# A change to a kernel

A Trainium2 kernel in raw Bass. Each change is traced through the code before it is run; then its result is given, and at the end why.

## The inputs

From the reference program:

~~~python
kernel_name = 'mk_early_fusion_d1_tok_img1024_r4_a8685e'
~~~

The reference program's inputs, by name, type and shape:

~~~text
x: float32 [8, 256, 64, 2]
txt: float32 [8, 512, 256]
L0_tok_log_dt: float32 [256]
L0_tok_inv_A_real: float32 [256, 64]
L0_tok_A_imag: float32 [256, 64]
L0_tok_B_ri: float32 [256, 64, 2]
L0_attn_Wq: float32 [256, 1024]
L0_attn_Wk: float32 [256, 256]
L0_attn_Wv: float32 [256, 256]
L0_attn_Wo: float32 [1024, 256]
L0_ffn_Wr: float32 [256, 8]
L0_ffn_br: float32 [8]
L0_ffn_W1: float32 [8, 256, 512]
L0_ffn_b1: float32 [8, 512]
L0_ffn_W2: float32 [8, 512, 256]
L0_ffn_b2: float32 [8, 256]
~~~

## The kernel

This version passes the check below. Parts that the changes do not touch are left out, as marked.

~~~python
import math
from contextlib import ExitStack
import numpy as np
import concourse.bass as bass
from concourse import mybir
P = 128
NB, SEQ, D = 8, 768, 256
IMG, TXT = 256, 512
NS = 64
HEADS, KV, DH = 16, 4, 64
GH = HEADS // KV
TT = SEQ // P
IT = IMG // P
KC = D // P
TOK = NB * SEQ
NE, FF, TOPK = 8, 512, 2
# ... lines 17 to 24 stand in the diff
F32 = mybir.dt.float32
F32R = mybir.dt.float32r
I32 = mybir.dt.int32
U32 = mybir.dt.uint32
ALU = mybir.AluOpType
ACT = mybir.ActivationFunctionType
AX = mybir.AxisListType
def hold(eng, sem, value):
    eng.wait_ge(sem, value)
    eng.nop(nofuse=True)
class Tally:
    def __init__(self, eng, sem, base=0):
        self.eng, self.sem, self.base, self.n = eng, sem, base, 0
    def mark(self, ins):
        self.n += 1
        ins.then_inc(self.sem, 1)
        return self.n
    def link(self, ins):
        self.eng.wait_ge(self.sem, self.base + self.mark(ins))
def vandermonde(nc, sem, io, ident, img_d):
    AN, BN = 4, 64
    GM = NB * AN
    HH = IMG // P
# ... lines 48 to 50 left out
    with ExitStack() as ctx:
        def sb(name, shape, dt=F32):
            return ctx.enter_context(nc.sbuf_tensor(name, shape, dt))
        logdt, dt = sb("logdt", [P, HH]), sb("dt", [P, HH])
        inva, aim = sb("inva", [P, HH, NS]), sb("aim", [P, HH, NS])
        bri = sb("bri", [P, HH, NS, 2])
# ... lines 57 to 61 left out
        b2 = sb("b2", [P, HH, NS, 2])
# ... lines 63 to 69 left out
        kt = sb("kt", [P, HH * 32, BN])
# ... lines 71 to 77 left out
        with nc.Block() as block:
            @block.sync
            def _(sp):
                sp.dma_start(logdt[:], io["log_dt"].rearrange("(a p) -> p a", p=P), allow_slow_non_contiguous=True).then_inc(loaded_a, 16)
                sp.dma_start(inva[:], io["inv_A_real"].rearrange("(a p) n -> p a n", p=P)).then_inc(loaded_a, 16)
                sp.dma_start(aim[:], io["A_imag"].rearrange("(a p) n -> p a n", p=P)).then_inc(loaded_a, 16)
                sp.dma_start(bri[:], io["B_ri"].rearrange("(a p) n r -> p a n r", p=P)).then_inc(loaded_a, 16)
                for c in range(NB):
                    sp.dma_start(cnat[:, c], io["x"][c].rearrange("(a p) n r -> p a n r", p=P)).then_inc(loaded_c, 16)
                out = img_d.rearrange("c (q j) (a b) -> j c a q b", j=4, a=AN)
                for hh in range(HH):
                    sp.wait_ge(bank_out, 4 * (hh + 1))
                    for j in range(4):
                        for c in range(NB):
                            sp.dma_start(out[j, c][:, hh * 32:hh * 32 + 32, :],
                                         kt[32 * j + AN * c:32 * j + AN * (c + 1), hh * 32:hh * 32 + 32, :]).then_inc(stored, 16)
                sp.wait_ge(stored, 16 * HH * 4 * NB)
            @block.gpsimd
            def _(pool):
                pool.memset(ident[:], 0.0).then_inc(id_ready, 1)
# ... lines 98 to 101 left out
            def _(act):
                act.wait_ge(loaded_a, 64)
                act.activation(nat[0][:], inva[:].rearrange("p a n -> p (a n)"), ACT.Exp).then_inc(exp_done, 1)
                for q in range(4):
                    act.wait_ge(tr_c, q + 1)
                    act.activation(ct[:].rearrange("p c r h -> p (c r h)")[:, 512 * q:512 * q + 512], ps[:, 1 + q], ACT.Copy).then_inc(ct_ready, 1)
                for q in range(8):
                    act.wait_ge(bank_full, q + 1)
                    act.activation(kt[:, 8 * q:8 * q + 8, :], ps[:, q].rearrange("p (q b) -> p q b", b=BN), ACT.Copy).then_inc(bank_out, 1)
            @block.tensor
            def _(pe):
# ... lines 113 to 125 left out
                for q in range(8):
                    if q in (1, 2, 3, 4):
                        pe.wait_ge(ct_ready, q)
                    lo = NS * (q // 4)
# ... lines 130 to 138 left out
            def _(v):
# ... lines 140 to 213 left out
def norm_in(nc, sem, io, ident, img_d, xnT_d):
    with ExitStack() as ctx:
        def sb(name, shape, dt=F32):
            return ctx.enter_context(nc.sbuf_tensor(name, shape, dt))
# ... lines 218 to 222 left out
        xn = sb("n_xn", [P, 2, TT, D])
# ... lines 224 to 230 left out
        LINKS = 2 * TT + 5
        with nc.Block() as block:
            @block.sync
            def _(sp):
                def load(b, q):
                    sp.dma_start(x[:, q, 0:IT, :], img_d[b].rearrange("(t p) d -> p t d", p=P)).then_inc(x_in[q], 16)
                    sp.dma_start(x[:, q, IT:TT, :], io["txt"][b].rearrange("(t p) d -> p t d", p=P)).then_inc(x_in[q], 16)
# ... lines 238 to 245 left out
            def _(v):
                with v.Fori(0, NB // 2) as k:
                    for q in range(2):
# ... lines 249 to 257 left out
                        v.wait_ge(dve, t.base + t.n)
                        v.tensor_scalar(ve[:], mv[:, :, 1], EPS, None, ALU.add).then_inc(var_ready, 1)
# ... lines 260 to 271 left out
            def _(pe):
# ... lines 273 to 285 left out
            def _(act):
                act.nop().then_inc(ps_free, 2)
                with act.Fori(0, NB // 2) as k:
                    for q in range(2):
# ... lines 290 to 293 left out
                        for n in range(3):
# ... lines 295 to 298 left out
                            out = act.activation(xt[:, q].rearrange("p c s -> p (c s)")[:, 512 * n:512 * n + 512], ps[:, q, n], ACT.Copy)
# ... lines 300 to 303 left out
                        act.dma_start(xnT_d[b], xt[:, q]).then_inc(stored[q], 16)
                for q in range(2):
                    act.wait_ge(stored[q], 16 * (NB // 2) + 16)
def attention(nc, sem, io, ident, xnT_d, oT_d):
    LAG = 3
    STEPS = GH * TT
    HALF = SEQ // 2
    CT = HALF // P
    GRP = 2 * CT
# ... lines 313 to 336 stand in the diff
        oT = sb("a_oT", [P, 2, HALF])
        S = ctx.enter_context(nc.psum_tensor("ps_s", [P, 2, 2, 512], F32))
# ... lines 339 to 348 stand in the diff
        def wait(eng, s, value):
# ... lines 350 to 364 stand in the diff
            return (s // GRP) % 2, (s % GRP) // 2, s % 2, s // GRP // 2
# ... lines 366 to 419 stand in the diff
                            last = pe.matmul(S[:, s % 2, r, 0:HALF], qT[:, par, 2 * hp + j, HALF * c + P * t:HALF * c + P * t + P],
                                             kT[:, par, w, HALF * r:HALF * r + HALF], start=(w == 0), stop=(w == 1))
                    last.then_inc(scores_ready, 1)
                def turn_probs(i, s):
                    pe.wait_ge(norm_ready, i * STEPS + s + 1)
                    for half in range(2):
                        wait(pe, probT_ready, (i * STEPS + s) * 2 - 1 + half)
                        for n in range(CT):
                            kt = CT * half + n
# ... lines 429 to 434 stand in the diff
                    for j in range(2):
                        last = pe.matmul(O[DH * j:DH * j + DH, 0:HALF], val[:, (par + (g < 0)) % 2, kt, :], probT[:, g % 2, kt, j, :],
                                         start=(kt == 0), stop=(kt == TT - 1))
                    if kt == TT - 1:
                        last.then_inc(pv_done, 1)
                def back(i, par, s):
                    if real(i, s - LAG) and s - LAG < STEPS:
                        turn_probs(i, s - LAG)
# ... lines 443 to 476 stand in the diff
                    act.activation(prob[:, s % RING, :].rearrange("p (r k) -> p r k", r=2), S[:, s % 2, :, 0:HALF], ACT.Exp,
                                   bias=nmax[:, s % RING:s % RING + 1], scale=1.0,
                                   accum_out=rsum[:, s % RING:s % RING + 1]).then_inc(exp_ready, 1)
                def copy_probT(i, s):
                    hp, t, j, c = where(s)
                    g = s // GRP
                    if s % GRP == 0:
                        wait(act, pv_done, i * NG + g - 1)
                    for half in range(2):
                        act.wait_ge(t_done, (i * STEPS + s) * 2 + half + 1)
                        act.activation(probT[:, g % 2, CT * half:CT * half + CT, j, P * t:P * t + P],
                                       T[:, half, 0:HALF].rearrange("p (k q) -> p k q", k=CT), ACT.Copy).then_inc(probT_ready, 1)
                def copy_o(i, g):
                    act.wait_ge(pv_done, i * NG + g + 1)
                    wait(act, o_stored[g % 2], (i * (NG // 2) + g // 2) * 16)
                    act.activation(oT[:, g % 2, :], O[:, 0:HALF], ACT.Copy).then_inc(o_out, 1)
                def store_o(i, g):
                    act.wait_ge(o_out, i * NG + g + 1)
                    it, gg = (i, g) if g >= 0 else (i - 1, g + NG)
                    act.dma_start(oT_d[it][:, gg % 2, HALF * (gg // 2):HALF * (gg // 2) + HALF], oT[:, g % 2, :]).then_inc(o_stored[g % 2], 16)
                def back(i, s):
                    g, k = (s - LAG - 2 * GRP) // GRP, (s - LAG - 2 * GRP) % GRP
                    if k == 0 and real(i, g):
                        copy_o(i, g)
                    n = s - LAG
                    if real(i, n) and n < STEPS:
# ... lines 503 to 514 stand in the diff
                    for s in range(STEPS, STEPS + LAG + GRP + 2):
# ... lines 516 to 523 stand in the diff
                with pool.Fori(0, NIT * STEPS // RING) as k:
                    for s in range(RING):
                        hold(pool, inv_ready, k * RING + s + 1)
# ... lines 527 to 590 stand in the diff
    with ExitStack() as ctx:
        def sb(name, shape, dt=F32):
            return ctx.enter_context(nc.sbuf_tensor(name, shape, dt))
        wo = sb("r_wo", [P, KV * 2, D])
        wr, br = sb("r_wr", [P, KC, NE]), sb("r_br", [P, NE])
        below, ones = sb("r_below", [P, P]), sb("r_ones", [P, P])
        eight = sb("r_eight", [P, NE])
        oT = sb("r_oT", [P, 3, KV, 2, P])
        st, mv = sb("r_st", [P, TT, 6]), sb("r_mv", [P, TT, 2])
        ve, sd, y, y2, rstd = (sb(f"r_s{n}", [P, TT]) for n in range(5))
        xn = sb("r_xn", [P, 2, TT, D])
        xT = sb("r_xT", [P, KC, SEQ])
# ... lines 603 to 616 left out
        w_in, const = sem("r_w_in"), sem("r_const")
# ... lines 618 to 628 left out
        def loop(iteration, drain, eng):
            iteration(0, 0)
            with eng.Fori(0, (NB - 2) // 2) as k:
                iteration(k * 2 + 1, 1)
                iteration(k * 2 + 2, 0)
            iteration(NB - 1, 1)
            drain()
        first = lambda b: isinstance(b, int) and b == 0
        with nc.Block() as block:
            @block.sync
            def _(sp):
                sp.dma_start(wo[:], io["Wo"].rearrange("(k p) n -> p k n", p=P)).then_inc(w_in, 16)
                sp.dma_start(wr[:], io["Wr"].rearrange("(k p) n -> p k n", p=P)).then_inc(w_in, 16)
                sp.dma_start(br[:], io["br"].unsqueeze(0).to_broadcast([P, NE])).then_inc(w_in, 16)
                oT_b = oT_d.rearrange("(b g) p h s -> b p g h s", g=KV)
                sp.nop().then_inc(oT_free, 3)
                def load(b):
                    for t in range(TT):
                        sp.wait_ge(oT_free, b * TT + t + 1)
                        for g in range(KV):
                            sp.dma_start(oT[:, t % 3, g], oT_b[b][:, g, :, P * t:P * t + P]).then_inc(oT_in[t % 3], 16)
                load(0)
                sp.dma_start(w1[:], io["W1"].rearrange("e (c p) f -> p e c f", p=P)).then_inc(weights_in, 16)
                load(1)
                sp.dma_start(b1[:], io["b1"].unsqueeze(0).to_broadcast([P, NE, FF])).then_inc(weights_in, 16)
                load(2)
                sp.dma_start(w2[:], io["W2"].rearrange("e (c p) f -> p e c f", p=P)).then_inc(weights_in, 16)
                load(3)
                sp.dma_start(b2[:], io["b2"].unsqueeze(0).to_broadcast([P, NE, D])).then_inc(weights_in, 16)
# ... lines 658 to 668 left out
            def _(pool):
# ... lines 670 to 673 left out
                pool.iota(eight[:], [[1, NE]], base=0, channel_multiplier=0, allow_small_or_imprecise_dtypes=True).then_inc(const, 1)
                pool.iota(base[:], [[STRIDE, NE]], base=0, channel_multiplier=0, allow_small_or_imprecise_dtypes=True).then_inc(const, 1)
                pool.iota(tile_no[:], [[1, NT]], base=0, channel_multiplier=0, allow_small_or_imprecise_dtypes=True).then_inc(const, 1)
                pool.memset(zeros[:], 0.0).then_inc(const, 1)
                pool.nop().then_inc(xn_free, 2)
                with pool.Fori(0, NB // 2) as k:
                    for q in range(2):
                        hold(pool, idx_ready, k * 2 + q + 2)
                        for t in range(TT):
                            for e in range(TOPK):
                                pool.indirect_dma_start(out=xs_d, out_offset=bass.IndirectOffsetOnAxis(ap=idx[:, q, e, t:t + 1], axis=0),
                                                        in_=xn[:, q, t, :], in_offset=None).then_inc(scattered[q], 16)
# ... lines 686 to 688 left out
            def _(pe):
                def project(b, t):
                    pe.wait_ge(oT_in[t % 3], b * (TT // 3 * KV * 16) + (t // 3 + 1) * KV * 16)
                    pe.wait_ge(h1_ready, b * TT + t + 1)
                    for c in range(KV * 2):
                        last = pe.matmul(A[:, t % 3, 0:D], oT[:, t % 3, c // 2, c % 2, :], wo[:, c, :], start=(c == 0), stop=(c == KV * 2 - 1))
                    last.then_inc(oT_free, 1)
# ... lines 696 to 715 left out
                def iteration(b, q):
                    for t in range(TT):
                        project(b, t)
                        if not first(b) and t == TURN_AT:
                            turn(b - 1, 1 - q)
                        if not first(b) and t == LOGITS_AT:
                            logits(b - 1)
                    if not first(b):
                        counts(b - 1)
# ... lines 725 to 732 left out
            def _(act):
# ... lines 734 to 743 left out
                def load(b, q):
                    act.dma_start(h1[:, b, 0:IT, :], img_d[b].rearrange("(t p) d -> p t d", p=P)).then_inc(h_in[q], 16)
                    act.dma_start(h1[:, b, IT:TT, :], io["txt"][b].rearrange("(t p) d -> p t d", p=P)).then_inc(h_in[q], 16)
                def iteration(b, q):
                    if not first(b):
                        turned(b - 1)
                        if not isinstance(b, int):
                            load(b + 1, 1 - q)
                        exp_gap(b - 1)
                    root(b)
# ... lines 754 to 760 left out
            def _(v):
                def add(b, q, t):
# ... lines 763 to 830 left out
                def iteration(b, q):
                    for t in range(TT + 1):
                        add(b, q, t)
                        if not first(b) and t == LOGITS_AT:
                            choose(b - 1)
                    norm(b, q)
                    if not first(b):
                        place(b - 1, 1 - q)
# ... lines 839 to 853 left out
    last = sb("t_last", [P, 1])
    jr, e, start, ind = (sb(f"t_{x}", [P, NT]) for x in ("jr", "e", "start", "ind"))
    k = Tally(v, dve)
    link, mark = k.link, k.mark
# ... lines 858 to 878 left out
def experts(nc, sem, ident, xs_d, ys_d, exp_i, src_i, pos, move, weights):
    RING = 4
    w1, w2, b1, b2 = weights
    with ExitStack() as ctx:
        def sb(name, shape, dt=F32):
            return ctx.enter_context(nc.sbuf_tensor(name, shape, dt))
        x, xT = sb("e_x", [P, RING, D]), sb("e_xT", [P, 2, D])
        h, hT, y = sb("e_h", [P, 2, FF]), sb("e_hT", [P, 2, FF]), sb("e_y", [P, RING, D])
        X = ctx.enter_context(nc.psum_tensor("ps_ex", [P, 2, 512], F32))
# ... lines 888 to 894 left out
        def wait(eng, s, value):
            if not isinstance(value, int) or value > 0:
                eng.wait_ge(s, value)
        where, moved, past = (sb(f"e_{x}", [P, NB * TOPK * TT]) for x in ("where", "moved", "past"))
        pos_dve = sem("e_pos_dve")
        def loop(eng, tile, between=None):
            for n in range(RING):
                tile(n, n)
            if between:
                between()
            with eng.Fori(1, NT // RING - 1) as k:
                for n in range(RING):
                    tile(k * RING + n, n)
            for n in range(RING):
                tile(NT - RING + n, n)
        def more(j, ahead):
            return not (isinstance(j, int) and j + ahead >= NT)
        def at(table, j):
            return table[0:1, bass.ds(j, 1)]
        with nc.Block() as block:
            @block.sync
            def _(sp):
                def load(j, n):
                    row = sp.value_load(at(src_i, j), min_val=0, max_val=SLOTS - P)
                    sp.dma_start(x[:, n, :], xs_d[bass.ds(row, P), :]).then_inc(x_in[n], 16)
                for n in range(RING):
                    load(n, n)
                def tile(j, n):
                    if more(j, RING):
                        sp.wait_ge(xt_done, j + 1)
                        load(j + RING, n)
                loop(sp, tile)
            @block.tensor
            def _(pe):
# ... lines 929 to 955 left out
                def tile(j, n):
                    q = n % 2
                    if more(j, 1):
                        turn_x(j + 1, (n + 1) % RING)
                    up(j, q, expert(j))
                    if not (isinstance(j, int) and j == 0):
                        down(j - 1, 1 - q, expert(j - 1))
                    turn_h(j, q)
# ... lines 964 to 967 left out
            def _(act):
# ... lines 969 to 979 left out
                def tile(j, n):
                    q = n % 2
                    if more(j, 1):
                        copy_x(j + 1, 1 - q)
                    relu_h(j, q)
                    if not (isinstance(j, int) and j < 2):
                        store(j - 2, (n - 2) % RING)
# ... lines 987 to 993 left out
            def _(v):
                def bias_h(j, q):
                    ex = v.value_load(at(exp_i, j), min_val=0, max_val=NE - 1)
                    v.wait_ge(h_done, j + 1)
                    wait(v, ht_done, j - 1)
                    v.tensor_tensor(h[:, q, :], H[:, q, :], b1[:, bass.ds(ex, 1), :].rearrange("p o f -> p (o f)"), ALU.add).then_inc(h_ready, 1)
                def bias_y(j, n):
# ... lines 1001 to 1003 left out
                    wait(v, stored[n], (j >> 2) * 16)
                    v.tensor_tensor(y[:, n, :], Y[:, q, 0:D], b2[:, bass.ds(ex, 1), :].rearrange("p o f -> p (o f)"), ALU.add).then_inc(y_ready, 1)
                def tile(j, n):
                    bias_h(j, n % 2)
                    if not (isinstance(j, int) and j == 0):
                        bias_y(j - 1, (n - 1) % RING)
# ... lines 1010 to 1019 left out
def combine(nc, sem, ys_d, h1, pos, gate, out):
    with ExitStack() as ctx:
        def sb(name, shape, dt=F32):
            return ctx.enter_context(nc.sbuf_tensor(name, shape, dt))
# ... lines 1024 to 1026 left out
        part, res = sb("c_part", [P, TT, D]), sb("c_res", [P, 2, TT, D])
# ... lines 1028 to 1030 left out
        with nc.Block() as block:
            @block.vector
            def _(v):
# ... lines 1034 to 1036 left out
                def total(b, k, q):
# ... lines 1038 to 1045 left out
                    for t in range(TT):
                        last = v.scalar_tensor_tensor(out=res[:, q, t, :], in0=yg[:, q, 1, t, :], scalar=gt[:, q, 1, t:t + 1], in1=part[:, t, :],
                                                      op0=ALU.mult, op1=ALU.add)
# ... lines 1049 to 1052 left out
                with v.Fori(0, NB // 2 - 1) as k:
# ... lines 1054 to 1059 left out
            def _(pool):
                with pool.Fori(0, NB // 2) as k:
# ... lines 1062 to 1066 left out
                                                        in_offset=bass.IndirectOffsetOnAxis(ap=idx[:, q, e, t:t + 1], axis=0)).then_inc(gathered[q], 16)
            @block.sync
            def _(sp):
                for q in range(2):
                    sp.nop().then_inc(stored[q], 16)
                with sp.Fori(0, NB // 2) as k:
                    for q in range(2):
                        sp.wait_ge(res_ready, k * 2 + q + 1)
# ... lines 1075 to 1083 stand in the diff
    xs_d = nc.dram_tensor("xs_d", (SLOTS, D), F32, kind="Internal").ap()
    ys_d = nc.dram_tensor("ys_d", (NT, P, D), F32, kind="Internal").ap()
    with ExitStack() as ctx:
        def sb(name, shape, dt=F32):
            return ctx.enter_context(nc.sbuf_tensor(name, shape, dt))
        def sem(name):
            return ctx.enter_context(nc.semaphore(name))
        ident = sb("ident", [P, P])
        vandermonde(nc, sem, io, ident, img_d)
        norm_in(nc, sem, io, ident, img_d, xnT_d)
        attention(nc, sem, io, ident, xnT_d, oT_d)
        h1 = sb("h1", [P, NB, TT, D])
        pos = sb("pos", [P, NB, TOPK, TT], U32)
        gate = sb("gate", [P, NB, TOPK, TT])
        run, base = sb("run", [P, NE]), sb("base", [P, NE])
        exp_i, src_i = sb("exp_i", [P, NT], I32), sb("src_i", [P, NT], I32)
        tail_i, move = sb("tail_i", [P, NE], I32), sb("move", [P, NE])
        with ExitStack() as held:
            def weight(name, shape):
                return held.enter_context(nc.sbuf_tensor(name, shape, F32))
            weights = (weight("ew1", [P, NE, KC, FF]), weight("ew2", [P, NE, FC, D]), weight("eb1", [P, NE, FF]), weight("eb2", [P, NE, D]))
            route(nc, sem, io, ident, img_d, oT_d, xs_d, h1, pos, gate, run, base, exp_i, src_i, tail_i, move, weights, sem("weights_in"))
            experts(nc, sem, ident, xs_d, ys_d, exp_i, src_i, pos, move, weights)
        combine(nc, sem, ys_d, h1, pos, gate, out)
# ... lines 1108 to 1119 stand in the diff
def kernel(**inputs):
    import numpy as _np
    import concourse.bacc as _bacc
# ... lines 1123 to 1131 stand in the diff
    args.append(nc.dram_tensor("out_0_dram", (NB, SEQ, D), F32, kind="ExternalOutput").ap())
    program(nc, *args)
    r = _run(nc, [arrays], core_ids=[0])
    return r.results[0]["out_0_dram"]
~~~

## The check

Each version is built for the chip and then run in the instruction-level simulator with its race detector on. The run must end, and the outputs must be finite and agree with the reference within bounds. A version can fail by a data race, a semaphore race, a deadlock, NaN or inf, wrong values, a read of memory that it has not written, or a refusal by the build. The simulator fills memory that was never written with NaN and refuses most reads of bytes that still belong to an earlier tile. The race detector takes semaphore waits and drains, with what follows from them, as order. Queue order serves between TensorE's matmuls and transposes, except in the row-tile case below; on another engine it does not order a compute instruction's write after an earlier compute instruction's read, whatever the distance. It also counts as data races, when nothing orders them, two engines on one PSUM bank and 32-partition quadrant, reads included; two matmuls from different row tiles of one tiling mode into one bank and quadrant; and two Pool instructions in which different Q7 cores both read or both write the same 16 partitions, the cores being counted from each operand's start partition. A wait on an engine's compute instruction covers its earlier compute instructions. Most reads of SBUF or PSUM bytes last written under another tensor's name are refused, padding included.

## Change 1, to the kernel above

~~~diff
--- before.py
+++ after.py
@@ -17,8 +17,6 @@
 FC = FF // P
 EPS = 1e-5
 NIT = NB * KV
-QKV = GH * DH + 2 * DH
-QK = GH * DH + DH
 STRIDE = TOK + P
 SLOTS = NE * STRIDE
 NT = TOK * TOPK // P + NE
@@ -313,24 +311,34 @@
     NG = STEPS // GRP
     RING = 4
     HL = 2 * DH
-    PROJ_AT = [3 * t for t in range(TT)]
-    TRQ_AT = [3 * t + 4 for t in range(TT)]
-    TRK_AT = [3 * t + 5 for t in range(TT)]
+    HH = DH // 2
+    TURN = [(0, 0), (0, 1), (1, 0), (1, 1)]
+    Q_USES = [(1 + 2 * n, "q", c, h) for n, (c, h) in enumerate(TURN)]
+    K_USES = [(9 + 2 * n, "k", c, h) for n, (c, h) in enumerate(TURN)]
+    V_USES = [(9 + 2 * n, "v", n, 0) for n in range(TT // 2)]
+    USES = [Q_USES, Q_USES, Q_USES + K_USES, Q_USES + V_USES]
+    FIRST = V_USES + K_USES + Q_USES
+    PER_BATCH = sum(len(u) for u in USES)
+    ROT_AT = {("q", 0): 4, ("q", 1): 9, ("k", 0): 14, ("k", 1): 19}
+    PAIRS = [("q", 0), ("q", 1)]
+    ROTS = [PAIRS, PAIRS, PAIRS + [("k", 0), ("k", 1)], PAIRS]
+    FIRST_ROTS = [("k", 0), ("k", 1)] + PAIRS
+    ROTS_BATCH = sum(len(u) for u in ROTS)
+    LINKS = 10
     VCOPY_AT = 22
-    LOADS = (1 + 3 * KC) * 16
-    LINKS = 4 * TT
+    Q_MOVES, K_MOVES = 4 * GH, 8
     with ExitStack() as ctx:
         def sb(name, shape, dt=F32):
             return ctx.enter_context(nc.sbuf_tensor(name, shape, dt))
-        cos, sin = sb("a_cos", [P, TT, QK]), sb("a_sin", [P, TT, QK])
-        xnT = sb("a_xnT", [P, KC, SEQ])
-        wg = sb("a_wg", [P, KC, QKV])
-        raw = sb("a_raw", [P, TT, QKV])
-        m1, m2, rot = sb("a_m1", [P, QK]), sb("a_m2", [P, QK]), sb("a_rot", [P, QK])
-        qs = sb("a_qs", [P, 2, (GH + 1) * HL + DH])
+        table = sb("a_table", [P, 2, 2, SEQ])
+        wq, wk, wv = sb("a_wq", [P, KC, 2, HEADS * HH]), sb("a_wk", [P, KC, 2, KV * HH]), sb("a_wv", [P, KC, KV * DH])
+        xnow, xnext = sb("a_xnow", [P, KC, SEQ]), sb("a_xnext", [P, KC, SEQ])
+        raw = sb("a_raw", [P, 2, 2, HALF])
+        prod = sb("a_prod", [P, 4, HALF])
+        qp, kp = sb("a_qp", [P, 2, 2, SEQ], F32R), sb("a_kp", [P, 2, 2, SEQ], F32R)
         qT = sb("a_qT", [P, 2, GH, SEQ], F32R)
         kT = sb("a_kT", [P, 2, 2, SEQ], F32R)
-        val = sb("a_val", [P, 2, TT, DH])
+        vraw, val = sb("a_vraw", [P, TT, KV * DH]), sb("a_val", [P, 2, TT, DH])
         nmax, rsum, inv = sb("a_nmax", [P, RING]), sb("a_rsum", [P, RING]), sb("a_inv", [P, RING])
         prob = sb("a_prob", [P, RING, SEQ])
         probT = sb("a_probT", [P, 2, TT, 2, HALF])
@@ -339,10 +347,9 @@
         T = ctx.enter_context(nc.psum_tensor("ps_t", [P, 2, 512], F32))
         O = ctx.enter_context(nc.psum_tensor("ps_o", [P, 512], F32))
         X = ctx.enter_context(nc.psum_tensor("ps_x", [P, 512], F32))
-        tables_in, xw_in = sem("a_tables_in"), sem("a_xw_in")
-        proj_done, trq_done, trk_done = sem("a_proj_done"), sem("a_trq_done"), sem("a_trk_done")
-        raw_ready, qs_ready, q_ready, k_ready, v_ready = (sem(f"a_{n}_ready") for n in ("raw", "qs", "q", "k", "v"))
-        dve, hi_ready = sem("a_dve"), sem("a_hi_ready")
+        tables_in, w_in, xnow_in, xnext_in = (sem(f"a_{n}_in") for n in ("tables", "w", "xnow", "xnext"))
+        x_done, x_out, dve, v_ready = (sem(f"a_{n}") for n in ("x_done", "x_out", "dve", "v_ready"))
+        q_in, k_in = ([sem(f"a_{n}_in{q}") for q in range(2)] for n in "qk")
         scores_ready, max_ready, exp_ready, inv_ready, norm_ready = (sem(f"a_{n}_ready") for n in ("scores", "max", "exp", "inv", "norm"))
         t_done, probT_ready, pv_done, o_out = sem("a_t_done"), sem("a_probT_ready"), sem("a_pv_done"), sem("a_o_out")
         o_stored = [sem(f"a_o_stored{q}") for q in range(2)]
@@ -350,15 +357,32 @@
             if not isinstance(value, int) or value > 0:
                 eng.wait_ge(s, value)
         def loop(eng, iteration, drain):
-            iteration(0, 0)
-            with eng.Fori(0, (NIT - 2) // 2) as k:
-                iteration(k * 2 + 1, 1)
-                iteration(k * 2 + 2, 0)
-            iteration(NIT - 1, 1)
+            for g in range(KV):
+                iteration(0, g)
+            with eng.Fori(1, NB - 1) as b:
+                for g in range(KV):
+                    iteration(b, g)
+            for g in range(KV):
+                iteration(NB - 1, g)
             if drain:
                 drain()
+        def use_no(b, g, n):
+            return b * PER_BATCH + (len(FIRST) + sum(len(u) for u in USES[:g]) + n)
+        def rot_no(b, g, n):
+            return b * ROTS_BATCH + (len(FIRST_ROTS) + sum(len(u) for u in ROTS[:g]) + n)
+        def uses(b, g):
+            if last_batch(b) and g == KV - 1:
+                return []
+            rows = USES[g][:len(Q_USES)] if last_batch(b) else USES[g]
+            return [(use_no(b, g, n), s, job, c, h, rot_no(b, g, n // 2), n // 2 + sum(len(u) for u in ROTS[:g])) for n, (s, job, c, h) in enumerate(rows)]
+        def rots(b, g):
+            if last_batch(b) and g == KV - 1:
+                return []
+            rows = PAIRS if last_batch(b) else ROTS[g]
+            return [(rot_no(b, g, n), n + sum(len(u) for u in ROTS[:g]), ROT_AT[job, c], job, c, use_no(b, g, 2 * n + 2)) for n, (job, c) in enumerate(rows)]
         def real(i, n):
             return n >= 0 or not (isinstance(i, int) and i == 0)
+        last_batch = lambda b: isinstance(b, int) and b == NB - 1
         last_it = lambda i: isinstance(i, int) and i == NIT - 1
         def where(s):
             s %= STEPS
@@ -366,54 +390,68 @@
         with nc.Block() as block:
             @block.sync
             def _(sp):
-                sp.dma_start(cos[:], io["cos"]).then_inc(tables_in, 16)
-                sp.dma_start(sin[:], io["sin"]).then_inc(tables_in, 16)
-                def load(n, b, g):
-                    wait(sp, proj_done, n * TT)
-                    sp.dma_start(xnT[:], xnT_d[b]).then_inc(xw_in, 16)
-                    for c in range(KC):
-                        rows = slice(P * c, P * c + P)
-                        sp.dma_start(wg[:, c, 0:GH * DH], io["Wq"][rows, GH * DH * g:GH * DH * (g + 1)]).then_inc(xw_in, 16)
-                        sp.dma_start(wg[:, c, GH * DH:QK], io["Wk"][rows, DH * g:DH * (g + 1)]).then_inc(xw_in, 16)
-                        sp.dma_start(wg[:, c, QK:QKV], io["Wv"][rows, DH * g:DH * (g + 1)]).then_inc(xw_in, 16)
-                load(0, 0, 0)
-                for g in range(1, KV):
-                    load(g, 0, g)
-                with sp.Fori(1, NB) as b:
-                    for g in range(KV):
-                        load(b * KV + g, b, g)
+                sp.dma_start(xnext[:], xnT_d[0]).then_inc(xnext_in, 16)
+                for c in range(KC):
+                    rows = slice(P * c, P * c + P)
+                    sp.dma_start(wv[:, c], io["Wv"][rows]).then_inc(w_in, 16)
+                    for h in range(2):
+                        half = slice(HH * h, HH * h + HH)
+                        sp.dma_start(wk[:, c, h].rearrange("p (x d) -> p x d", d=HH), io["Wk"][rows].rearrange("p (x d) -> p x d", d=DH)[:, :, half]).then_inc(w_in, 16)
+                        sp.dma_start(wq[:, c, h].rearrange("p (x d) -> p x d", d=HH), io["Wq"][rows].rearrange("p (x d) -> p x d", d=DH)[:, :, half]).then_inc(w_in, 16)
+                sp.dma_start(table[:], io["rotary"]).then_inc(tables_in, 16)
+                sp.dma_start(xnow[:], xnT_d[0]).then_inc(xnow_in, 16)
+                def move_k(par, g):
+                    for w in range(2):
+                        for x in range(2):
+                            for h in range(2):
+                                at = DH * (x ^ w) + HH * h
+                                sp.dma_start(kT[at:at + HH, par, w, :], kp[HH * g:HH * g + HH, x, h, :]).then_inc(k_in[par], 16)
+                def move_q(par, rot):
+                    sp.wait_ge(dve, rot * LINKS + LINKS)
+                    for x in range(2):
+                        for h in range(2):
+                            at = DH * x + HH * h
+                            for j in range(GH):
+                                sp.dma_start(qT[at:at + HH, par, j, :], qp[HH * j:HH * j + HH, x, h, :]).then_inc(q_in[par], 16)
+                def iteration(b, g):
+                    i, par = b * KV + g, g % 2
+                    if last_batch(b) and g == KV - 1:
+                        return
+                    if g == 0 and not last_batch(b):
+                        sp.wait_ge(x_done, use_no(b, 0, 0))
+                        sp.dma_start(xnext[:], xnT_d[b + 1]).then_inc(xnext_in, 16)
+                    wait(sp, scores_ready, i * STEPS)
+                    if g == KV - 1:
+                        sp.wait_ge(dve, rot_no(b, g, 0) * LINKS)
+                    move_k(1 - par, (g + 1) % KV)
+                    if g == KV - 1:
+                        sp.wait_ge(x_done, use_no(b, KV - 2, len(Q_USES)))
+                        sp.dma_start(xnow[:], xnT_d[b + 1]).then_inc(xnow_in, 16)
+                    move_q(1 - par, rot_no(b, g, 1))
+                sp.wait_ge(dve, 2 * LINKS)
+                move_k(0, 0)
+                move_q(0, len(FIRST_ROTS) - 1)
+                loop(sp, iteration, None)
             @block.tensor
             def _(pe):
-                def project(n, t):
-                    if t == 0:
-                        pe.wait_ge(xw_in, n * LOADS + LOADS)
-                        wait(pe, k_ready, n * TT)
-                    elif t == 1:
-                        pe.wait_ge(raw_ready, n * TT + 1)
+                def project(n, job, c, h, xn, g):
+                    wait(pe, x_out, n)
+                    if job == "v":
+                        for t in range(2):
+                            tok = slice(P * (2 * c + t), P * (2 * c + t) + P)
+                            for k in range(KC):
+                                last = pe.matmul(X[:, KV * DH * t:KV * DH * (t + 1)], xn[:, k, tok], wv[:, k, :], start=(k == 0), stop=(k == KC - 1))
                     else:
-                        pe.wait_ge(k_ready, n * TT + t - 1)
-                    for c in range(KC):
-                        last = pe.matmul(X[:, 0:QKV], xnT[:, c, P * t:P * t + P], wg[:, c, :], start=(c == 0), stop=(c == KC - 1))
-                    last.then_inc(proj_done, 1)
-                def turn_q(n, t):
-                    pe.wait_ge(qs_ready, n * TT + t + 1)
-                    if t < TT - 1:
-                        pe.wait_ge(raw_ready, n * TT + t + 2)
-                    else:
-                        pe.wait_ge(k_ready, n * TT + t)
-                    for h in range(GH):
-                        last = pe.transpose(X[:, P * h:P * h + P], qs[:, t % 2, HL * h:HL * h + HL], ident[:])
-                    last.then_inc(trq_done, 1)
-                def turn_k(n, t):
-                    pe.wait_ge(q_ready, n * TT + t + 1)
-                    for h in range(2):
-                        at = GH * HL + DH * h
-                        last = pe.transpose(X[:, P * h:P * h + P], qs[:, t % 2, at:at + HL], ident[:])
-                    last.then_inc(trk_done, 1)
-                def scores(i, par, s):
+                        for k in range(KC):
+                            w = wq[:, k, h, P * g:P * g + P] if job == "q" else wk[:, k, h, :]
+                            last = pe.matmul(X[:, 0:HALF], w, xn[:, k, HALF * c:HALF * c + HALF], start=(k == 0), stop=(k == KC - 1))
+                    last.then_inc(x_done, 1)
+                def scores(b, g, s):
+                    i, par = b * KV + g, g % 2
                     hp, t, j, c = where(s)
                     if s == 0:
-                        pe.wait_ge(k_ready, i * TT + TT)
+                        pe.wait_ge(k_in[par], (b * 2 + (g // 2 + 1)) * (K_MOVES * 16))
+                        pe.wait_ge(q_in[par], (b * 2 + (g // 2 + 1)) * (Q_MOVES * 16))
                     wait(pe, exp_ready, i * STEPS + s - 1)
                     for r in range(2):
                         for w in range(2):
@@ -429,6 +467,8 @@
                             last = pe.transpose(T[:, half, P * n:P * n + P], prob[:, s % RING, P * kt:P * kt + P], ident[:])
                         last.then_inc(t_done, 1)
                 def values(i, par, g, kt):
+                    if g == 0 and kt == 0:
+                        pe.wait_ge(v_ready, i + 1)
                     if kt == 0:
                         pe.wait_ge(probT_ready, (i * NG + g) * 2 * GRP + 2 * GRP)
                         wait(pe, o_out, i * NG + g)
@@ -443,34 +483,40 @@
                     g, kt = (s - LAG - GRP) // GRP, (s - LAG - GRP) % GRP
                     if real(i, g):
                         values(i, par, g, kt)
-                def iteration(i, par):
+                def iteration(b, g):
+                    i, par = b * KV + g, g % 2
+                    now = {s: rest for rest in uses(b, g) for s in (rest[1],)}
                     for s in range(STEPS):
-                        scores(i, par, s)
-                        if not last_it(i):
-                            if s in PROJ_AT:
-                                project(i + 1, PROJ_AT.index(s))
-                            if s in TRQ_AT:
-                                turn_q(i + 1, TRQ_AT.index(s))
-                            if s in TRK_AT:
-                                turn_k(i + 1, TRK_AT.index(s))
+                        scores(b, g, s)
+                        if s in now:
+                            n, _, job, c, h, _, _ = now[s]
+                            if (g, s) == (0, Q_USES[0][0]):
+                                pe.wait_ge(xnow_in, b * 16 + 16)
+                            if (g, s) == (KV - 2, K_USES[0][0]):
+                                pe.wait_ge(xnext_in, b * 16 + 32)
+                            project(n, job, c, h, xnow if job == "q" and g < KV - 1 else xnext, (g + 1) % KV)
                         back(i, par, s)
                 def drain():
                     for s in range(STEPS, STEPS + LAG + GRP):
                         back(NIT - 1, 1, s)
-                project(0, 0)
-                for t in range(TT):
-                    if t < TT - 1:
-                        project(0, t + 1)
-                    turn_q(0, t)
-                    turn_k(0, t)
+                pe.wait_ge(xnext_in, 16)
+                pe.wait_ge(w_in, 16 * 5 * KC)
+                for n, (_, job, c, h) in enumerate(FIRST):
+                    project(n, job, c, h, xnext, 0)
                 loop(pe, iteration, drain)
             @block.scalar
             def _(act):
-                def copy_raw(n, t):
-                    act.wait_ge(proj_done, n * TT + t + 1)
-                    if t == 0:
-                        wait(act, v_ready, n)
-                    act.activation(raw[:, t, :], X[:, 0:QKV], ACT.Copy).then_inc(raw_ready, 1)
+                def evacuate(n, job, c, h, rot, at, b):
+                    act.wait_ge(x_done, n + 1)
+                    if job == "v":
+                        if c == 0:
+                            wait(act, v_ready, b * KV)
+                        out = act.activation(vraw[:, 2 * c:2 * c + 2, :], X[:].rearrange("p (t d) -> p t d", t=2), ACT.Copy)
+                    else:
+                        if h == 0 and not (isinstance(rot, int) and rot < 2):
+                            act.wait_ge(dve, (rot - 2) * LINKS + 4)
+                        out = act.activation(raw[:, at % 2, h, :], X[:, 0:HALF], ACT.Copy)
+                    out.then_inc(x_out, 1)
                 def exps(i, s):
                     act.wait_ge(max_ready, i * STEPS + s + 1)
                     wait(act, t_done, (i * STEPS + s - RING + 1) * 2)
@@ -503,12 +549,15 @@
                         copy_probT(i, n)
                     if k == 1 and real(i, g):
                         store_o(i, g)
-                def iteration(i, par):
+                def iteration(b, g):
+                    i = b * KV + g
+                    now = {s: rest for rest in uses(b, g) for s in (rest[1],)}
                     for s in range(STEPS):
                         if real(i, s - 1):
                             exps(i, s - 1)
-                        if not last_it(i) and s in PROJ_AT:
-                            copy_raw(i + 1, PROJ_AT.index(s))
+                        if s in now:
+                            n, _, job, c, h, rot, at = now[s]
+                            evacuate(n, job, c, h, rot, at, b + 1)
                         back(i, s)
                 def drain():
                     exps(NIT - 1, STEPS - 1)
@@ -516,8 +565,9 @@
                         back(NIT - 1, s)
                     for q in range(2):
                         act.wait_ge(o_stored[q], NIT * NG // 2 * 16)
-                for t in range(TT):
-                    copy_raw(0, t)
+                for n, (_, job, c, h) in enumerate(FIRST):
+                    rot = (n - len(V_USES)) // 2
+                    evacuate(n, job, c, h, rot, rot, 0)
                 loop(act, iteration, drain)
             @block.gpsimd
             def _(pool):
@@ -527,64 +577,63 @@
                         pool.tensor_scalar(prob[:, s, :], prob[:, s, :], inv[:, s:s + 1], 1.0, ALU.mult, ALU.mult).then_inc(norm_ready, 1)
             @block.vector
             def _(v):
-                def heads(ap):
-                    return ap.rearrange("p (h d) -> p h d", d=DH)
-                def rotate(n, t, part):
-                    k = Tally(v, dve, n * LINKS + t * 4)
-                    x, c, s = raw[:, t, 0:QK], cos[:, t, :], sin[:, t, :]
-                    lo, hi = slice(0, DH // 2), slice(DH // 2, DH)
-                    parts = qs[:, t % 2, 0:(GH + 1) * HL].rearrange("p (h r d) -> p h r d", r=2, d=DH)
+                def rotate(rot, at, job, c, part, made, free):
+                    k = Tally(v, dve, rot * LINKS)
+                    k.n = 2 * part
+                    tok = slice(HALF * c, HALF * c + HALF)
+                    lower, upper = raw[:, at % 2, 0, :], raw[:, at % 2, 1, :]
+                    cos, sin = table[:, "qk".index(job), 0, tok], table[:, "qk".index(job), 1, tok]
+                    parts = qp if job == "q" else kp
+                    out = [prod[:, 0, :], prod[:, 2, :]]
                     if part == 0:
-                        v.wait_ge(raw_ready, n * TT + t + 1)
-                        k.mark(v.tensor_tensor(m1[:], x, c, ALU.mult))
-                        k.mark(v.tensor_tensor(heads(m2[:])[:, :, lo], heads(x)[:, :, hi], heads(s)[:, :, lo], ALU.mult))
-                        k.mark(v.tensor_tensor(heads(m2[:])[:, :, hi], heads(x)[:, :, lo], heads(s)[:, :, hi], ALU.mult))
-                    elif part == 1:
-                        v.wait_ge(dve, k.base + 3)
-                        v.tensor_tensor(rot[:], m1[:], m2[:], ALU.add).then_inc(dve, 1)
-                        v.wait_ge(dve, k.base + 4)
-                        v.tensor_copy(parts[:, :, 0, :].bitcast(F32R), heads(rot[:])).then_inc(hi_ready, 1)
-                    else:
-                        v.wait_ge(hi_ready, n * TT + t + 1)
-                        v.tensor_copy(qs[:, t % 2, (GH + 1) * HL:], parts[:, GH, 0, :])
-                        v.tensor_tensor(parts[:, :, 1, :].bitcast(F32R), heads(rot[:]), parts[:, :, 0, :], ALU.subtract).then_inc(qs_ready, 1)
-                def copy_q(n, par, t):
-                    v.wait_ge(trq_done, n * TT + t + 1)
-                    v.tensor_copy(qT[:, par, :, P * t:P * t + P], X[:].rearrange("p (h q) -> p h q", h=GH)).then_inc(q_ready, 1)
-                def copy_k(n, par, t):
-                    v.wait_ge(trk_done, n * TT + t + 1)
-                    v.tensor_copy(kT[:, par, :, P * t:P * t + P], X[:, 0:2 * P].rearrange("p (h q) -> p h q", h=2)).then_inc(k_ready, 1)
-                def copy_v(n, par):
+                        v.wait_ge(x_out, made)
+                        k.mark(v.tensor_tensor(prod[:, 0, :], lower, cos, ALU.mult))
+                        k.mark(v.tensor_tensor(prod[:, 1, :], upper, sin, ALU.mult))
+                        return
+                    if part == 1:
+                        k.mark(v.tensor_tensor(prod[:, 2, :], upper, cos, ALU.mult))
+                        k.mark(v.tensor_tensor(prod[:, 3, :], lower, sin, ALU.mult))
+                        return
+                    v.wait_ge(dve, k.base + k.n)
+                    if part == 2:
+                        k.mark(v.tensor_tensor(out[0], prod[:, 0, :], prod[:, 1, :], ALU.subtract))
+                        k.mark(v.tensor_tensor(out[1], prod[:, 2, :], prod[:, 3, :], ALU.add))
+                    if part == 3:
+                        if free:
+                            v.wait_ge(*free)
+                        for h in range(2):
+                            k.mark(v.tensor_copy(parts[:, 0, h, tok], out[h]))
+                    if part == 4:
+                        for h in range(2):
+                            k.mark(v.tensor_tensor(parts[:, 1, h, tok], out[h], parts[:, 0, h, tok].bitcast(F32), ALU.subtract))
+                def copy_v(n, par, g):
                     wait(v, pv_done, (n - 1) * NG)
-                    v.tensor_copy(val[:, par], raw[:, :, QK:QKV]).then_inc(v_ready, 1)
+                    v.tensor_copy(val[:, par], vraw[:, :, DH * g:DH * g + DH]).then_inc(v_ready, 1)
                 def maxima(i, s):
                     v.wait_ge(scores_ready, i * STEPS + s + 1)
                     v.tensor_reduce(nmax[:, s % RING:s % RING + 1], S[:, s % 2, :, 0:HALF], AX.XY, ALU.max, negate=True).then_inc(max_ready, 1)
                 def invert(i, s):
                     v.wait_ge(exp_ready, i * STEPS + s + 1)
                     v.reciprocal(inv[:, s % RING:s % RING + 1], rsum[:, s % RING:s % RING + 1]).then_inc(inv_ready, 1)
-                def iteration(i, par):
+                def iteration(b, g):
+                    i, par = b * KV + g, g % 2
+                    moved = {"q": (q_in[par], (b * 2 + (g // 2 + 1)) * (Q_MOVES * 16)), "k": (k_in[1], (b * 2 + 2) * (K_MOVES * 16))}
                     for s in range(STEPS):
                         maxima(i, s)
                         if real(i, s - 1):
                             invert(i, s - 1)
-                        if not last_it(i):
-                            if s in TRK_AT:
-                                copy_k(i + 1, 1 - par, TRK_AT.index(s))
-                            if s in TRQ_AT:
-                                copy_q(i + 1, 1 - par, TRQ_AT.index(s))
-                            for part in range(3):
-                                if s - 1 - part in PROJ_AT:
-                                    rotate(i + 1, PROJ_AT.index(s - 1 - part), part)
-                            if s == VCOPY_AT:
-                                copy_v(i + 1, 1 - par)
-                v.wait_ge(tables_in, 32)
-                for t in range(TT):
-                    for part in range(3):
-                        rotate(0, t, part)
-                    copy_q(0, 0, t)
-                    copy_k(0, 0, t)
-                copy_v(0, 0)
+                        for rot, at, first, job, c, made in rots(b, g):
+                            if first <= s < first + 5:
+                                rotate(rot, at, job, c, s - first, made, moved[job] if c == 0 else None)
+                        if s == VCOPY_AT and not last_it(i):
+                            if g == KV - 1:
+                                v.wait_ge(x_out, use_no(b + 1, 0, 0))
+                            copy_v(i + 1, 1 - par, (g + 1) % KV)
+                v.wait_ge(tables_in, 16)
+                for rot, (job, c) in enumerate(FIRST_ROTS):
+                    for part in range(5):
+                        rotate(rot, rot, job, c, part, len(V_USES) + 2 * rot + 2, None)
+                copy_v(0, 0, 0)
                 loop(v, iteration, lambda: invert(NIT - 1, STEPS - 1))
 def route(nc, sem, io, ident, img_d, oT_d, xs_d, h1, pos, gate, run, base, exp_i, src_i, tail_i, move, weights, weights_in):
     w1, w2, b1, b2 = weights
@@ -1075,9 +1124,9 @@
                         sp.dma_start(out[k * 2 + q].rearrange("(t p) d -> p t d", p=P), res[:, q]).then_inc(stored[q], 16)
                 for q in range(2):
                     sp.wait_ge(stored[q], NB // 2 * 16 + 16)
-def program(nc, x, txt, log_dt, inv_A_real, A_imag, B_ri, Wq, Wk, Wv, Wo, Wr, br, W1, b1, W2, b2, cos, sin, out):
+def program(nc, x, txt, log_dt, inv_A_real, A_imag, B_ri, Wq, Wk, Wv, Wo, Wr, br, W1, b1, W2, b2, rotary, out):
     io = dict(x=x, txt=txt, log_dt=log_dt, inv_A_real=inv_A_real, A_imag=A_imag, B_ri=B_ri, Wo=Wo, Wr=Wr, br=br,
-              W1=W1, b1=b1, W2=W2, b2=b2, cos=cos, sin=sin, Wq=Wq, Wk=Wk, Wv=Wv)
+              W1=W1, b1=b1, W2=W2, b2=b2, rotary=rotary, Wq=Wq, Wk=Wk, Wv=Wv)
     img_d = nc.dram_tensor("img_d", (NB, IMG, D), F32, kind="Internal").ap()
     xnT_d = nc.dram_tensor("xnT_d", (NB, P, KC, SEQ), F32, kind="Internal").ap()
     oT_d = nc.dram_tensor("oT_d", (NIT, P, 2, SEQ), F32, kind="Internal").ap()
@@ -1108,12 +1157,9 @@
 def rotary_tables():
     f = np.float32
     inv_freq = (f(1.0) / f(10000.0) ** (np.arange(0, DH, 2, dtype=f) / f(DH))).astype(f)
-    angle = np.arange(SEQ, dtype=f)[:, None] * inv_freq[None, :]
-    scale = np.array([DH ** -0.5] * GH + [1.0], f)
-    def table(half_a, half_b):
-        t = scale[None, :, None] * np.concatenate([half_a, half_b], 1)[:, None, :]
-        return np.ascontiguousarray(t.reshape(TT, P, QK).transpose(1, 0, 2).astype(f))
-    return table(np.cos(angle), np.cos(angle)), table(-np.sin(angle), np.sin(angle))
+    angle = inv_freq[:, None] * np.arange(SEQ, dtype=f)[None, :]
+    both = np.tile(np.stack([np.cos(angle), np.sin(angle)], 1), (P // (DH // 2), 1, 1))
+    return np.ascontiguousarray(np.stack([both * f(DH ** -0.5), both], 1).astype(f))
 _INS = ["x", "txt", "L0_tok_log_dt", "L0_tok_inv_A_real", "L0_tok_A_imag", "L0_tok_B_ri",
         "L0_attn_Wq", "L0_attn_Wk", "L0_attn_Wv", "L0_attn_Wo",
         "L0_ffn_Wr", "L0_ffn_br", "L0_ffn_W1", "L0_ffn_b1", "L0_ffn_W2", "L0_ffn_b2"]
@@ -1123,9 +1169,8 @@
     from concourse import mybir as _mybir
     from concourse.bass_utils import run_bass_kernel_spmd as _run
     nc = _bacc.Bacc("TRN2", target_bir_lowering=False, num_devices=1)
-    cos, sin = rotary_tables()
     arrays, args = {}, []
-    for name, a in [(n, inputs[n]) for n in _INS] + [("cos", cos), ("sin", sin)]:
+    for name, a in [(n, inputs[n]) for n in _INS] + [("rotary", rotary_tables())]:
         a = _np.ascontiguousarray(a)
         arrays[f"in_{name}_dram"] = a
         args.append(nc.dram_tensor(f"in_{name}_dram", a.shape, _mybir.dt.from_np(a.dtype), kind="ExternalInput").ap())
~~~

### Trace

1. The diff, hunk by hunk.
- Constants: `QKV`, `QK` go.
- Schedules: `USES`, `ROTS`, `FIRST`, `FIRST_ROTS`, `ROT_AT`, `LINKS = 10`, `Q_MOVES = 16`, `K_MOVES = 8`.
- SBUF: `table`, `wq/wk/wv`, `xnow/xnext`, `raw`, `prod`, `qp/kp`, `vraw`; new semaphores.
- `loop` becomes batch-wise; numbering helpers are added.
- SP loads weights once and moves `qp/kp` into `qT/kT` by DMA.
- PE `project` now emits transposed q/k and plain v into bank X; `values` waits `v_ready`.
- ACT `evacuate` replaces `copy_raw`; DVE `rotate` gets five parts; `copy_v` reads `vraw`.
- The host builds one `rotary` table.

2. Numbering. `USES` lengths are 4, 4, 8 and 4+3=7, so `PER_BATCH` = 23; `FIRST` = 3+4+4 = 11. `use_no(0,0,0)` = 11 and `use_no(0,KV-1,4)` = 11+16+4 = 31. In the last batch, g=0..2 gives four uses each. `ROTS` lengths are 2, 2, 4, 2, so `ROTS_BATCH` = 10 and `FIRST_ROTS` = 4; rots g=2 start at 8, g=3 at 12, next batch at 14. In the last batch the shortened g=2 row has no successor, so no count shifts.

3. Do Q and V/K uses belong to the right targets? Iteration g projects q for group (g+1)%KV. At g=3 it uses next-batch `xnext`. K at g=2 projects all KV heads of the next batch: `K_USES` run with job "k", hence `xnext`. V at g=3, `xnext`. Q for g=0..2 uses `xnow`. The sources are consistent.

4. X bank handshake. Use n waits `x_out >= n`, and ACT waits `x_done >= n+1`. Slots are 1,3,5,7,9,11,13,15, so `now` is unambiguous. In PE order, use at s precedes `back(s)`; ACT evacuates at s after `exps(s-1)`. PE's next use at s+2 needs that evacuation. `exps(s-1)` needs max and `t_done` for s-1-RING+1 = s-4, which PE did at step s-1 (LAG 3). This closes.

5. `raw` slots. ACT before writing half 0 of rot waits `dve >= (rot-2)*10+4`, the four products. Slot is `at % 2`; in iterations, at = n//2 + sum of rows: g=0: 0,1; g=1: 2,3; g=2: 4..7; g=3: 8,9,(10,11). Parity of rot equals parity of at, as 4 and 10 are even. For V uses at g=3, n=4..6, rot is unused. In the first phase rot = (n-3)//2, at the same. Half 1 follows half 0 on the queue, after the wait. Closed.

6. DVE rotate and `made`. `use_no(b,g,2n+2)`: after both halves of rot n, `x_out` counts base+2n+2. Right for g=0..2; for g=3 rots are PAIRS, uses Q first. First phase: 3+2rot+2. Timing: uses at s=1,3 give x_out before step 4; 5,7 before 9; 9,11 before 14; 13,15 before 19. `ROT_AT` 19 runs to 23 = STEPS-1 (GH*TT = 24). Good. Does DVE blocking at step 4 starve ACT? ACT's step 3 needs `exps(2)`, max 2, issued at DVE step 2. PE step 3 needs `exp_ready` s-1 = 2, exps(1). Closed.

7. Product hazards inside DVE. `prod` from rot r is read in parts 2, 3 and 4; the next rot's part 0 writes `prod[:,0]`, last read by part 4 of the preceding rot. The race rule says queue order does not order a write after an earlier read. Part 0 waits `x_out >= made`. ACT evacuated that rot r after `dve >= (r-2)*10+4`, which does not cover rot r-1's part 4. Between them on DVE come, in the loop, `maxima` and `invert` with waits: part 4 of rot r-1 at s=8, rot r part 0 at s=9, where `maxima(9)` waits `scores_ready` and `invert(8)` waits `exp_ready >= 9`; `exps(8)` waited `max_ready` for step 8. But maxima(8) precedes the rotate at step 8. `exps(8)` therefore does not cover part 4 at s=8. Does any wait cover part 4's reads of `prod[:,0]`? DVE's `maxima(9)` is issued after it and its `max_ready` only returns to DVE by `invert(9)` at step 10. At step 9, part 0 follows `maxima(9)`, `invert(8)` and the `x_out` wait.

8. The other gap, start-up: rot 0 part 4 then rot 1 part 0 back to back. Part 0 has only `v.wait_ge(x_out, made)`, with `x_out` for rot 1 needing no dve wait (rot<2). Part 0 writes `prod[:, 0, :]` through `v.tensor_tensor(prod[:, 0, :], lower, cos, ALU.mult)`. Part 4 reads `out[0] = prod[:, 0, :]`. Is there an own-engine wait between? In part 4, `v.wait_ge(dve, k.base + k.n)` runs with k.n = 8, covering parts 0–3 only. Part 4's first instruction raises dve to 9 and its second to 10; nothing waits 9 before part 0 of rot 1.

9. Could the `x_out` wait carry the order transitively? For rot 1, made = 3+2+2 = 7; evacuations 5 and 6 have rot=1, so the condition `rot < 2` skips the dve wait. Apart from the waits for loads, PE's uses wait only on `x_out`. At start-up SP's dve waits feed only `k_in`/`q_in`, which nothing on this path consumes. For rot 2, ACT waits only `dve >= 4`. No path carries part 4's completion.

10. Is this write-after-read counted on DVE? The check states that on an engine other than TensorE, queue order does not order a write after an earlier read, whatever the distance. The Vector page of the Trainium skill describes a pipeline drain between operations but calls it no data-visibility fence and says that it does not make a same-engine read-after-write safe. Part 4's second instruction reads `prod[:,2]`, and rot 1 part 1 writes `prod[:,2]`, equally unordered.

11. Does an earlier pair share the pattern in the passing code? There, `m1` was read by part 1, and part 2 waited `hi_ready`, made after it, so the next part 0 had its order from an explicit wait. The new code has no such wait after part 4, so the pattern is genuinely new.

12. Remaining places. `qp`: part 3 with c==0 waits `moved`, the q DMA for the current group; c=1 follows. `kp`: `k_in[1]` at (2b+2)*128 covers the g=3 move of this batch, issued in SP iteration g=2 after `scores_ready`. `kT` has moves per iteration, two per batch per parity: 128 each, matching.

13. `xnow` reload waits `x_done >= use_no(b,2,4)`, past the last `xnow` use. `xnext` reload at g=0 waits 11+23b, past V and Q of the former batch. `vraw` reload waits `v_ready >= 4(b+1)`, past four copies. DMA moves change no dtype width: F32R to F32R. The 32-partition starts are legal for DMA. Table shape [P,2,2,SEQ] matches the host stack.

14. Forecast: the first rotations at start-up leave `prod` rewritten by rot 1 with rot 0's last subtractions unordered, on every schedule, before any later exposure. The detector should report a data race on `a_prod`.

Verdict before the run: it fails with a data race (chance of passing: 14 in 100).

### Result

The version was refused by the build.

~~~text
ValueError: only gpsimd can initiate dmas that cast (dtypes that differ, or float32r to float32r), but attempted to cast in_=AP(tensor=SBTensorHandle(name='a_kp', shape=VecI64([128, 2, 2, 768]), dtype=dt.float32r, base_partition=0, manual_sbuf_range=None, manual_base_name=None, donated_from=None), offset=0, ap=[[3072, 32], [1, 768]], const_val=None, runtime_checks=(), dep_tracking_offset=None) to out=AP(tensor=SBTensorHandle(name='a_kT', shape=VecI64([128, 2, 2, 768]), dtype=dt.float32r, base_partition=0, manual_sbuf_range=None, manual_base_name=None, donated_from=None), offset=0, ap=[[3072, 32], [1, 768]], const_val=None, runtime_checks=(), dep_tracking_offset=None)
  line 1143, in program: attention(nc, sem, io, ident, xnT_d, oT_d)
  line 391, in attention: @block.sync
  line 432, in _: move_k(0, 0)
  line 408, in move_k: sp.dma_start(kT[at:at + HH, par, w, :], kp[HH * g:HH * g + HH, x, h, :]).then_inc(k_in[par], 16)
~~~

## Trying a fix

The message refuses a DMA issued by `sp` from `a_kp` to `a_kT`, both `float32r`: only gpsimd may start a DMA that casts, and float32r to float32r counts as a cast. Change 1 declares `qp` and `kp` as `F32R`, as `qT` and `kT` already were, and adds `move_k` and `move_q`. `move_k(0, 0)` is refused first; `move_q` has the same slip. The vector engine has already written `float32r` values, so a move needs only a plain 4-byte copy: an `F32` view on both sides. Issuing from gpsimd would put the waits of the moves into its normalising loop. The race of steps 7 to 9 also stands: nothing orders part 0 of rotation 1 after part 4 of rotation 0 on `prod`. A wait for `dve` at `k.base`, `LINKS` = 10 counts per earlier rotation, supplies that order.

~~~diff
--- before.py
+++ after.py
@@ -406,5 +406,5 @@
                             for h in range(2):
                                 at = DH * (x ^ w) + HH * h
-                                sp.dma_start(kT[at:at + HH, par, w, :], kp[HH * g:HH * g + HH, x, h, :]).then_inc(k_in[par], 16)
+                                sp.dma_start(kT[at:at + HH, par, w, :].bitcast(F32), kp[HH * g:HH * g + HH, x, h, :].bitcast(F32)).then_inc(k_in[par], 16)
                 def move_q(par, rot):
                     sp.wait_ge(dve, rot * LINKS + LINKS)
@@ -413,5 +413,5 @@
                             at = DH * x + HH * h
                             for j in range(GH):
-                                sp.dma_start(qT[at:at + HH, par, j, :], qp[HH * j:HH * j + HH, x, h, :]).then_inc(q_in[par], 16)
+                                sp.dma_start(qT[at:at + HH, par, j, :].bitcast(F32), qp[HH * j:HH * j + HH, x, h, :].bitcast(F32)).then_inc(q_in[par], 16)
                 def iteration(b, g):
                     i, par = b * KV + g, g % 2
@@ -587,4 +587,5 @@
                     out = [prod[:, 0, :], prod[:, 2, :]]
                     if part == 0:
+                        wait(v, dve, k.base)
                         v.wait_ge(x_out, made)
                         k.mark(v.tensor_tensor(prod[:, 0, :], lower, cos, ALU.mult))
~~~

Both moves become plain copies of values that `rotate` already wrote as `float32r`, and the bytes stay as they are. The new wait asks for 10 counts per earlier rotation, all raised by earlier instructions of the same engine, so it cannot deadlock, and it orders every reuse of `prod`. The main risk is a build rule that wants the producer of a `float32r` matmul operand to write that type, which an `F32` DMA into `qT` or `kT` would break. Chance of passing: 66 in 100.

The patched version passed the check.

The run confirms that an `F32` DMA into `qT` and `kT` is accepted, so the build risk in the forecast did not arise. The patched version was not run on a chip. The views cure the refusal and keep every move on `sp`. The wait on `dve` orders the reuse of `prod`; no run tested it alone, so the race itself is not shown by a run. No other place needs mending.

## Why change 1 failed

The rule is on the Trainium skill's DMA page: a float32r source is read as float32, so a float32r destination always casts, and a cast needs SWDGE from GpSimd. SP is an HWDGE queue.

In the version before the change, `qT` and `kT` were written by DVE `tensor_copy` from PSUM, so no DMA met a float32r destination.

With both ends viewed as `F32`, source and destination agree and nothing is converted: the DMA carries the bits that DVE wrote through the float32r tensors `qp` and `kp`.

On a chip. The build refuses this version, so no program exists and nothing reaches a chip.

The trace in hindsight. Step 13 went wrong: "DMA moves change no dtype width: F32R to F32R." It took equal dtypes to mean no cast. The `F32R` declarations, the `sp.dma_start` lines and the DMA page's feature table (cast: SWDGE only, with float32r named) showed the refusal before any run.

The race of steps 7 to 10 was not reached in the failing version, as the build stops first. By the check's rule on queue order it is a race: the last `dve` wait before part 0 of rotation 1 covers parts 0 to 3 of rotation 0. The patched version adds the missing order, so its pass does not test whether the detector would have reported it. Step 14 ranked it first only because the refusal had been missed.

Step 4 is off by one without harm: the `t_done` count for `exps(s-1)` is reached with the turn of s-5, which PE does at step s-2, so its conclusion stands.

To carry over. When a change turns an engine copy into a DMA, check the dtype of both ends against the issuing queue: a float32r destination counts as a cast even from a float32r source, and only GpSimd may start it.
